# First full version of a fused pre-LayerNorm layer: folded latent attention and a Hadamard-folded gated FFN on hand-written semaphore queues

A Trainium2 kernel in raw Bass, reviewed for correctness before it was run.

## The reference

~~~python
import numpy as np
import jax
import jax.numpy as jnp
def _softmax(x, axis=-1):
    return jax.nn.softmax(x, axis=axis)
def _gelu(x):
    return jax.nn.gelu(x, approximate=True)
def _silu(x):
    return jax.nn.silu(x)
def _sigmoid(x):
    return jax.nn.sigmoid(x)
def _layernorm(x, axis=-1, eps=1e-05):
    m = jnp.mean(x, axis=axis, keepdims=True)
    v = jnp.var(x, axis=axis, keepdims=True)
    return (x - m) / jnp.sqrt(v + eps)
def _scatter_add(tgt, idx, src, axis=0):
    return tgt.at[idx].add(src)
def _segment_sum(src, seg, n):
    return jax.ops.segment_sum(src, seg, n)
kernel_name = 'mk_seq_preln_d1_jaxref_r4_d8db09'
def setup_inputs(seed: int=0):
    np.random.seed(seed)
    _w = jnp.asarray
    def _L0_attn_setup():
        import jax, jax.numpy as jnp
        import numpy as np
        B, T, D_MODEL = (4, 1024, 512)
        D_LATENT = 128
        D_COMP = 64
        THETA = 10000.0
        LN_EPS = 1e-05
        def _rope_tables(seq_len: int, dim: int):
            inv_freq = 1.0 / THETA ** (jnp.arange(0, dim, 2, dtype=jnp.float32) / dim)
            freqs = jnp.arange(seq_len, dtype=jnp.float32)[:, None] * inv_freq[None, :]
            cos = jnp.concatenate([jnp.cos(freqs), jnp.cos(freqs)], axis=-1)
            sin = jnp.concatenate([jnp.sin(freqs), jnp.sin(freqs)], axis=-1)
            return (cos, sin)
        def _rotate_half(x):
            x1, x2 = jnp.split(x, 2, axis=-1)
            return jnp.concatenate([-x2, x1], axis=-1)
        key = jax.random.key(seed)
        ks = jax.random.split(key, 8)
        s = 0.02
        return {'x': jax.random.normal(ks[0], (B, T, D_MODEL), dtype=jnp.float32), 'W_to_kv': jax.random.normal(ks[1], (D_LATENT, D_MODEL), dtype=jnp.float32) * s, 'W_compress': jax.random.normal(ks[2], (D_COMP, D_LATENT), dtype=jnp.float32) * s, 'ln_gamma': jnp.ones((D_COMP,), dtype=jnp.float32), 'ln_beta': jnp.zeros((D_COMP,), dtype=jnp.float32), 'W_q_comp': jax.random.normal(ks[3], (D_COMP, D_COMP), dtype=jnp.float32) * s, 'W_kv_comp': jax.random.normal(ks[4], (2 * D_COMP, D_COMP), dtype=jnp.float32) * s, 'W_comp2lat': jax.random.normal(ks[5], (D_LATENT, D_COMP), dtype=jnp.float32) * s, 'W_out_res': jnp.zeros((D_MODEL, D_LATENT), dtype=jnp.float32), 'b_out_res': jnp.zeros((D_MODEL,), dtype=jnp.float32)}
    _L0_attn_in = _L0_attn_setup()
    def _L0_ffn_setup():
        import jax, jax.numpy as jnp
        import numpy as np
        B, S, D, H = (4, 512, 512, 2048)
        def fwht(x):
            orig_shape = x.shape
            n = orig_shape[-1]
            x = x.reshape(-1, n)
            h = 1
            while h < n:
                xb = x.reshape(-1, n // (2 * h), 2, h)
                a = xb[:, :, 0, :]
                b = xb[:, :, 1, :]
                x = jnp.stack([a + b, a - b], axis=2).reshape(-1, n)
                h *= 2
            scale = jnp.asarray(1.0 / np.sqrt(n), dtype=x.dtype)
            return (x * scale).reshape(orig_shape)
        key = jax.random.key(seed)
        kx, k1, k2, k3 = jax.random.split(key, 4)
        x = jax.random.normal(kx, (B, S, D), dtype=jnp.float32)
        W1 = jax.random.normal(k1, (H, D), dtype=jnp.float32) * (1.0 / np.sqrt(D))
        W2 = jax.random.normal(k2, (D, H), dtype=jnp.float32) * (1.0 / np.sqrt(H))
        W3 = jax.random.normal(k3, (H, D), dtype=jnp.float32) * (1.0 / np.sqrt(D))
        return {'x': x, 'W1': W1, 'W2': W2, 'W3': W3}
    _L0_ffn_in = _L0_ffn_setup()
    _d = {'L0_attn_x': _L0_attn_in['x'], 'L0_attn_W_to_kv': _L0_attn_in['W_to_kv'], 'L0_attn_W_compress': _L0_attn_in['W_compress'], 'L0_attn_ln_gamma': _L0_attn_in['ln_gamma'], 'L0_attn_ln_beta': _L0_attn_in['ln_beta'], 'L0_attn_W_q_comp': _L0_attn_in['W_q_comp'], 'L0_attn_W_kv_comp': _L0_attn_in['W_kv_comp'], 'L0_attn_W_comp2lat': _L0_attn_in['W_comp2lat'], 'L0_attn_W_out_res': _L0_attn_in['W_out_res'], 'L0_attn_b_out_res': _L0_attn_in['b_out_res'], 'L0_ffn_W1': _L0_ffn_in['W1'], 'L0_ffn_W2': _L0_ffn_in['W2'], 'L0_ffn_W3': _L0_ffn_in['W3']}
    _x0 = _d['L0_attn_x']
    _d['L0_attn_x'] = jax.random.normal(jax.random.fold_in(jax.random.key(seed), 1), (8, 1024, 512), dtype=_x0.dtype)
    del _x0
    return _d
def reference(L0_attn_x, L0_attn_W_to_kv, L0_attn_W_compress, L0_attn_ln_gamma, L0_attn_ln_beta, L0_attn_W_q_comp, L0_attn_W_kv_comp, L0_attn_W_comp2lat, L0_attn_W_out_res, L0_attn_b_out_res, L0_ffn_W1, L0_ffn_W2, L0_ffn_W3):
    def _L0_attn_ref(x, W_to_kv, W_compress, ln_gamma, ln_beta, W_q_comp, W_kv_comp, W_comp2lat, W_out_res, b_out_res):
        import jax, jax.numpy as jnp
        import numpy as np
        B, T, D_MODEL = (4, 1024, 512)
        D_LATENT = 128
        D_COMP = 64
        THETA = 10000.0
        LN_EPS = 1e-05
        def _rope_tables(seq_len: int, dim: int):
            inv_freq = 1.0 / THETA ** (jnp.arange(0, dim, 2, dtype=jnp.float32) / dim)
            freqs = jnp.arange(seq_len, dtype=jnp.float32)[:, None] * inv_freq[None, :]
            cos = jnp.concatenate([jnp.cos(freqs), jnp.cos(freqs)], axis=-1)
            sin = jnp.concatenate([jnp.sin(freqs), jnp.sin(freqs)], axis=-1)
            return (cos, sin)
        def _rotate_half(x):
            x1, x2 = jnp.split(x, 2, axis=-1)
            return jnp.concatenate([-x2, x1], axis=-1)
        Bx, Tx, _ = x.shape
        dc = W_compress.shape[0]
        kv_latent = x @ W_to_kv.T
        c = kv_latent @ W_compress.T
        mu = jnp.mean(c, axis=-1, keepdims=True)
        var = jnp.mean((c - mu) ** 2, axis=-1, keepdims=True)
        ch = (c - mu) * jax.lax.rsqrt(var + LN_EPS) * ln_gamma + ln_beta
        q = ch @ W_q_comp.T
        kv = ch @ W_kv_comp.T
        k, v = jnp.split(kv, 2, axis=-1)
        cos, sin = _rope_tables(Tx, dc)
        q = q * cos + _rotate_half(q) * sin
        k = k * cos + _rotate_half(k) * sin
        scale = 1.0 / jnp.sqrt(jnp.float32(dc))
        scores = jnp.einsum('btd,bsd->bts', q, k) * scale
        causal = jnp.tril(jnp.ones((Tx, Tx), dtype=bool))
        scores = jnp.where(causal[None], scores, jnp.float32(-1e+30))
        attn = jax.nn.softmax(scores, axis=-1)
        o = jnp.einsum('bts,bsd->btd', attn, v)
        z = o @ W_comp2lat.T
        out = z @ W_to_kv + z @ W_out_res.T + b_out_res
        return out
    def _L0_ffn_ref(x, W1, W2, W3):
        import jax, jax.numpy as jnp
        import numpy as np
        B, S, D, H = (4, 512, 512, 2048)
        def fwht(x):
            orig_shape = x.shape
            n = orig_shape[-1]
            x = x.reshape(-1, n)
            h = 1
            while h < n:
                xb = x.reshape(-1, n // (2 * h), 2, h)
                a = xb[:, :, 0, :]
                b = xb[:, :, 1, :]
                x = jnp.stack([a + b, a - b], axis=2).reshape(-1, n)
                h *= 2
            scale = jnp.asarray(1.0 / np.sqrt(n), dtype=x.dtype)
            return (x * scale).reshape(orig_shape)
        up_gate = jnp.einsum('bsd,hd->bsh', x, W1)
        up_lin = jnp.einsum('bsd,hd->bsh', x, W3)
        hidden = jax.nn.silu(up_gate) * up_lin
        hidden = fwht(hidden)
        out = jnp.einsum('bsh,dh->bsd', hidden, W2)
        return out
    x = L0_attn_x
    x = x + _L0_attn_ref(_layernorm(x, axis=-1), L0_attn_W_to_kv, L0_attn_W_compress, L0_attn_ln_gamma, L0_attn_ln_beta, L0_attn_W_q_comp, L0_attn_W_kv_comp, L0_attn_W_comp2lat, L0_attn_W_out_res, L0_attn_b_out_res)
    x = x + _L0_ffn_ref(_layernorm(x, axis=-1), L0_ffn_W1, L0_ffn_W2, L0_ffn_W3)
    return x
_drawn_inputs = setup_inputs
def setup_inputs(seed=0):
    import zlib
    import numpy as np
    out = dict(_drawn_inputs(seed))
    spreads = {'L0_attn_ln_gamma': (1.0, 0.6),
     'L0_attn_ln_beta': (0.0, 0.8),
     'L0_attn_W_out_res': (0.0, 0.8),
     'L0_attn_b_out_res': (0.0, 0.8)}
    factors = {'L0_attn_W_to_kv': 8.0,
     'L0_attn_W_compress': 8.0,
     'L0_attn_W_q_comp': 8.0,
     'L0_attn_W_kv_comp': 8.0,
     'L0_attn_W_comp2lat': 8.0}
    for name, (base, spread) in spreads.items():
        noise = np.random.default_rng([zlib.crc32(name.encode()), seed]).standard_normal(out[name].shape)
        drawn = base * np.exp(spread * noise) if base else spread * noise
        out[name] = jnp.asarray(drawn.astype(out[name].dtype))
    for name, factor in factors.items():
        out[name] = (out[name] * factor).astype(out[name].dtype)
    return out
~~~

## The kernel

A first version; none has passed the check yet.

The kernel computes the whole layer in sixteen chunks of 512 tokens. It folds LayerNorm centring, gamma, beta and the output projections into small weights, and folds the Walsh-Hadamard transform into W2. Operands are split into high and low parts in float32r or float16 to keep accuracy at fast matmul rates. A `Program` class queues instructions per engine and turns recorded dependencies into semaphore waits. Weight preparation is interleaved with the first chunk's attention, and each later chunk's attention is interleaved with the previous chunk's FFN.

~~~python
from contextlib import ExitStack
import numpy as np
import concourse.bass as bass
from concourse import mybir
F32 = mybir.dt.float32
F32R = mybir.dt.float32r
F16 = mybir.dt.float16
BF16 = mybir.dt.bfloat16
I32 = mybir.dt.int32
ALU = mybir.AluOpType
ACT = mybir.ActivationFunctionType
AX = mybir.AxisListType
NC = 16
NH = 16
EPS = 1e-5
WTK, WCT, WQ, WK, WV, WCL, WOR, GB, BIAS, NSM = 0, 512, 576, 640, 704, 832, 896, 1408, 1410, 1922
HAD, IDN, IDD, MSK, NCST = 0, 128, 256, 320, 576
class Program:
    ENG = ("tensor", "vector", "scalar", "gpsimd", "sync")
    def __init__(self, nc, ctx):
        self.nc, self.ctx = nc, ctx
        self.queue = {e: [] for e in self.ENG}
        self.sems, self.count = {}, {}
    def sem(self, name):
        if name not in self.sems:
            self.sems[name] = self.ctx.enter_context(self.nc.semaphore(name))
            self.count[name] = 0
        return self.sems[name]
    def put(self, eng, fn, waits, sem, by=1):
        self.sem(sem)
        self.count[sem] += by
        self.queue[eng].append((fn, [w for w in waits if w is not None], sem, by))
        return sem, self.count[sem]
    def play(self, eng_name, eng):
        seen = {}
        for fn, waits, sem, by in self.queue[eng_name]:
            for s, v in waits:
                if seen.get(s, 0) < v:
                    eng.wait_ge(self.sems[s], v)
                    seen[s] = v
            fn(eng).then_inc(self.sems[sem], by)
def build_kernel(nc, x, xT, w13, w2, small, cst, tab, out):
    with ExitStack() as ctx:
        P = Program(nc, ctx)
        def sb(name, shape, dt):
            return ctx.enter_context(nc.sbuf_tensor(name, shape, dt))
        WA = sb("WA", [128, NH * 2048], F16)
        W2 = sb("W2s", [128, NH, 2, 512], F16)
        ring = sb("ring", [128, 8, 512], F32)
        xnT = [sb(f"xnT{i}", [128, 2, 4, 512], F16) for i in range(2)]
        sil = sb("sil", [128, 512], F32)
        hd = sb("hd", [128, 512], F32)
        hT = sb("hT", [128, 2, 2, 512], F16)
        cosT = sb("cosT", [128, 1024], F32)
        sinT = sb("sinT", [128, 1024], F32)
        Q = sb("Q", [128, 512], F32R)
        Kh = sb("Kh", [128, 1024], F32R)
        Kl = sb("Kl", [128, 1024], F32R)
        V = sb("V", [128, 8, 128], F16)
        xraw = sb("xraw", [128, 2, 512], F32)
        xh = sb("xh", [128, 512], F32R)
        xl = sb("xl", [128, 512], F32R)
        VT = sb("VT", [128, 512], F32R)
        xs = sb("xs", [128, 512], F32)
        xnp = sb("xnp", [128, 2, 512], F16)
        PB = sb("PB", [128, 1024], F32)
        Ph = sb("Ph", [128, 1024], F16)
        Pl = sb("Pl", [128, 1024], F16)
        PT = sb("PT", [128, 2, 1024], F16)
        oh = sb("oh", [128, 128], F32R)
        ol = sb("ol", [128, 128], F32R)
        Mh = sb("Mh", [128, 512], F32R)
        Ml = sb("Ml", [128, 512], F32R)
        bb = sb("bb", [128, 512], F32)
        Wc = sb("Wc", [128, 4, 128], F32R)
        Wph = sb("Wph", [128, 4, 128], F32R)
        Wpl = sb("Wpl", [128, 4, 128], F32R)
        cs = sb("cst_s", [128, NCST], F32)
        id16 = sb("id16", [128, 128], F16)
        idbf = sb("idbf", [128, 128], BF16)
        one1 = sb("one1", [128, 1], BF16)
        srow = sb("srow", [128, 2, 2048], BF16)
        st = sb("st", [128, 160], F32)
        sti = sb("sti", [128, 160], I32)
        afs = sb("afs", [128, 80], F32)
        pbias = sb("pbias", [128, 4], F32)
        sbf = sb("sbf", [128, 32], BF16)
        xTc = xs
        wsm = xnT[1][:, :, :, :].rearrange("p a b c -> p (a b c)").bitcast(F32)
        Fw = WA[:, :].bitcast(F32)
        F0, F1 = Fw[:, 0:8192], Fw[:, 8192:16384]
        XY = ctx.enter_context(nc.psum_tensor("XY", [128, 1024], F32))
        PG = ctx.enter_context(nc.psum_tensor("PG", [128, 512], F32))
        PU = ctx.enter_context(nc.psum_tensor("PU", [128, 512], F32))
        PD = ctx.enter_context(nc.psum_tensor("PD", [128, 4, 512], F32))
        X, Y = XY[:, 0:512], XY[:, 512:1024]
        X16, Y16 = X.bitcast(F16), Y.bitcast(F16)
        had, idn = cs[:, HAD:HAD + 128], cs[:, IDN:IDN + 128]
        idd, msk = cs[:, IDD:IDD + 64], cs[:, MSK:MSK + 256]
        gam, bet = wsm[:, GB:GB + 1], wsm[:, GB + 1:GB + 2]
        def mm(parts, waits, sem="pe"):
            def go(e):
                for o, l, r, a, z in parts:
                    last = e.matmul(o, l, r, start=a, stop=z)
                return last
            return P.put("tensor", go, waits, sem)
        def tr(parts, ident, waits, sem="pe"):
            def go(e):
                for o, i in parts:
                    last = e.transpose(o, i, ident)
                return last
            return P.put("tensor", go, waits, sem)
        def act(o, i, func, waits, sem="act", **kw):
            return P.put("scalar", lambda e: e.activation(o, i, func, **kw), waits, sem)
        def tt(o, a, b, op, waits, sem="dve", eng="vector"):
            return P.put(eng, lambda e: e.tensor_tensor(o, a, b, op), waits, sem)
        def ts(o, a, s1, s2, op0, op1, waits, sem="dve"):
            if op1 is None:
                return P.put("vector", lambda e: e.tensor_scalar(o, a, s1, None, op0), waits, sem)
            return P.put("vector", lambda e: e.tensor_scalar(o, a, s1, s2, op0, op1), waits, sem)
        def stt(o, a, s, b, op0, op1, waits, sem="dve"):
            return P.put("vector", lambda e: e.scalar_tensor_tensor(o, a, s, b, op0, op1), waits, sem)
        def red(o, i, op, waits, sem="dve", **kw):
            return P.put("vector", lambda e: e.tensor_reduce(o, i, AX.X, op, **kw), waits, sem)
        def dma(o, i, waits, sem):
            return P.put("sync", lambda e: e.dma_start(o, i), waits, sem, 16)
        def rsqrt(v, y, t, ti, waits):
            k = ts(ti, v.bitcast(I32), 1, None, ALU.logical_shift_right, None, waits)
            k = ts(y.bitcast(I32), ti, -1.0, 1597463007.0, ALU.mult, ALU.add, [k])
            for _ in range(4):
                k = tt(t, y, y, ALU.mult, [k])
                k = tt(t, t, v, ALU.mult, [k])
                k = ts(t, t, -0.5, 1.5, ALU.mult, ALU.add, [k])
                k = tt(y, y, t, ALU.mult, [k])
            return k
        T = {}
        k_sm = dma(wsm[:, 0:NSM], small, [], "d_small")
        k_cst = dma(cs[:, :], cst, [], "d_cst")
        k_tab = [dma(t[:, :], tab[i], [], f"d_tab{i}") for i, t in enumerate((cosT, sinT))]
        def load_x(n):
            for t in range(4):
                r = (n % 2) * 4 + t
                w = [T["store", n - 2, t]] if n >= 2 else ([T["wp", NH - 1]] if n == 1 else [])
                T["x", n, t] = dma(ring[:, r, :], x[(n * 4 + t) * 128:(n * 4 + t + 1) * 128, :], w, f"d_x{r}")
        def load_xT(n, k):
            w = [T["xl", n, k - 2]] if k >= 2 else ([T["xl", n - 1, k + 2]] if n else [])
            T["xT", n, k] = dma(xraw[:, k % 2, :], xT[n, :, k, :], w, f"d_xT{k % 2}")
        load_xT(0, 0)
        load_xT(0, 1)
        load_x(0)
        for q in range(4):
            T["w2", q] = dma(F0[:, q * 2048:(q + 1) * 2048], w2[:, q * 2048:(q + 1) * 2048], [], f"d_w2{q}")
        k_i16 = act(id16[:, :], idn, ACT.Copy, [k_cst])
        k_ibf = act(idbf[:, :], idn, ACT.Copy, [k_cst])
        k_one = P.put("gpsimd", lambda e: e.memset(one1[:, :], 1.0), [], "pool")
        def small_weights():
            m1, m2 = st[:, 0:1], st[:, 1:2]
            k1 = red(m1, wsm[:, WTK:WTK + 512], ALU.add, [k_sm])
            k1 = ts(m1, m1, 1.0 / 512, None, ALU.mult, None, [k1])
            kt = ts(PB[:, 0:512], wsm[:, WTK:WTK + 512], m1, None, ALU.subtract, None, [k1])
            k2 = red(m2, wsm[:, WCT:WCT + 64], ALU.add, [k_sm])
            k2 = ts(m2, m2, 1.0 / 64, None, ALU.mult, None, [k2])
            kc = ts(PB[:, 512:576], wsm[:, WCT:WCT + 64], m2, None, ALU.subtract, None, [k2])
            km = mm([(X[:, k * 64:(k + 1) * 64], PB[:, k * 128:(k + 1) * 128], PB[:, 512:576], True, True)
                     for k in range(4)], [kt, kc])
            xv = X[:, 0:256].rearrange("p (k c) -> p k c", k=4)
            kh = P.put("vector", lambda e: e.tensor_copy(Wc[:, :, 0:64], xv), [km], "dve")
            T["Wc"] = tt(Wc[:, :, 64:128], xv, Wc[:, :, 0:64].bitcast(F32), ALU.subtract, [kh])
            wf = PB[:, 0:512].rearrange("p (i c) -> p i c", i=4)
            ks = [km]
            for i, base in ((0, WQ), (2, WK)):
                for h in range(2):
                    src = wsm[:, base:base + 64]
                    ks.append(ts(wf[:, i, h * 64:h * 64 + 64], src, 1.0, None, ALU.mult, None, [k_sm, km]))
                    ks.append(ts(wf[:, i + 1, h * 64:h * 64 + 32], src[:, 32:64], -1.0, None, ALU.mult, None, [km]))
                    ks.append(ts(wf[:, i + 1, h * 64 + 32:h * 64 + 64], src[:, 0:32], 1.0, None, ALU.mult, None, [km]))
            kb = mm([(Y[:, i:i + 1], wf[0:64, i, :], bet[0:64, :], True, True) for i in range(4)], [ks[-1]])
            T["pbias"] = P.put("vector", lambda e: e.tensor_copy(pbias[:, :], Y[:, 0:4]), [kb], "dve")
            wg = xs[:, :].rearrange("p (i c) -> p i c", i=4)
            kg = ts(wg, wf, gam, None, ALU.mult, None, [ks[-1]])
            kh = P.put("vector", lambda e: e.tensor_copy(Wph[:, :, :], wg), [kg], "dve")
            T["Wp"] = tt(Wpl[:, :, :], wg, Wph[:, :, :].bitcast(F32), ALU.subtract, [kh])
            ka = tt(PB[:, 512:1024], wsm[:, WTK:WTK + 512], wsm[:, WOR:WOR + 512], ALU.add, [k_sm, km])
            k1 = mm([(Y[0:64, :], wsm[:, WCL:WCL + 64], PB[:, 512:1024], True, True)], [ka, T["pbias"]])
            k1 = P.put("vector", lambda e: e.tensor_copy(PB[0:64, 0:512], Y[0:64, :]), [k1, T["Wp"], kb], "dve")
            k1 = mm([(X, wsm[0:64, WV:WV + 128], PB[0:64, 0:512], True, True)], [k1, T["Wc"]])
            kM = P.put("vector", lambda e: e.tensor_copy(PB[:, 512:1024], X), [k1], "dve")
            kb = mm([(Y, bet[0:64, :].broadcast_to([64, 128]), PB[0:64, 512:1024], True, True)], [kM, k1])
            T["bb"] = tt(bb[:, :], Y, wsm[:, BIAS:BIAS + 512], ALU.add, [kb])
            kg = ts(PB[:, 0:512], PB[:, 512:1024], gam, None, ALU.mult, None, [kM])
            kh = P.put("vector", lambda e: e.tensor_copy(Mh[:, :], PB[:, 0:512]), [kg], "dve")
            T["M"] = tt(Ml[:, :], PB[:, 0:512], Mh[:, :].bitcast(F32), ALU.subtract, [kh])
        def attention(n):
            c, first = n % 2, n == 0
            pos = c * 512
            steps = []
            def stats():
                load_x(n)
            def xstats():
                for t in range(4):
                    r = (n % 2) * 4 + t
                    k = P.put("vector", lambda e, t=t, r=r: e.bn_stats(st[:, 8 + 6 * t:14 + 6 * t], ring[:, r, :]),
                              [T["x", n, t]], "dve")
                    T["xs1", n, t] = k
                for t in range(4):
                    r = (n % 2) * 4 + t
                    k = P.put("vector", lambda e, t=t: e.bn_aggr(st[:, 32 + 2 * t:34 + 2 * t], st[:, 8 + 6 * t:14 + 6 * t]),
                              [T["xs1", n, t]], "dve")
                    T["xb", n, t] = tt(ring[:, r, :], ring[:, r, :], bb[:, :], ALU.add,
                                       [T["xs1", n, t], T["bb"]], "pool", "gpsimd")
                T["xst", n] = k
            def conv(k):
                def go():
                    w = [T["xT", n, k], T["cp", n, k - 1] if k else T.get(("cp", n - 1, 3))]
                    T["xh", n, k] = act(xh[:, :], xraw[:, k % 2, :], ACT.Copy, w)
                    T["xl", n, k] = tt(xl[:, :], xraw[:, k % 2, :], xh[:, :].bitcast(F32), ALU.subtract,
                                       [T["xh", n, k], w[1]])
                    if k < 2:
                        load_xT(n, k + 2)
                return go
            def cproj(k):
                def go():
                    T["cp", n, k] = mm([(X, Wc[:, k, :], xh[:, :], k == 0, False),
                                        (X, Wc[:, k, :], xl[:, :], False, k == 3)],
                                       [T["xl", n, k], T["Wc"], T.get("Xfree")])
                return go
            def latent():
                T["cT"] = act(xTc[:, :], X, ACT.Copy, [T["cp", n, 3], T.get("xsfree"), T.get("Wp")])
                T["Xfree"] = T["cT"]
            def latent2():
                T["ct"] = mm([(Y[:, t * 64:t * 64 + 64], xTc[:, t * 128:(t + 1) * 128], idd, True, True)
                              for t in range(4)], [T["cT"], T.get("Yfree"), k_cst])
            def norm1():
                c0, c1 = PB[:, 0:256], PB[:, 256:512]
                c3 = c0.rearrange("p (t c) -> p t c", t=4)
                k0 = P.put("vector", lambda e: e.tensor_copy(c0, Y[:, 0:256]), [T["ct"], T.get("PBfree"), T.get("M")], "dve")
                T["Yfree"] = k0
                k = tt(c1, c0, c0, ALU.mult, [k0])
                k = red(st[:, 40:44], c1.rearrange("p (t c) -> p t c", t=4), ALU.add, [k])
                var = st[:, 32:40].rearrange("p (t c) -> p t c", t=4)[:, :, 1]
                k2 = ts(st[:, 44:48], var, EPS, EPS * EPS, ALU.mult, ALU.add, [T["xst", n]])
                k = stt(st[:, 48:52], st[:, 40:44], 1.0 / 64, st[:, 44:48], ALU.mult, ALU.add, [k, k2])
                k = rsqrt(st[:, 48:52], st[:, 52:56], st[:, 56:60], sti[:, 0:4], [k])
                k = ts(st[:, 52:56], st[:, 52:56], 256.0, None, ALU.mult, None, [k])
                cn = c1.rearrange("p (t c) -> p t c", t=4)
                k = tt(cn, c3, st[:, 52:56].unsqueeze(2).broadcast_to([128, 4, 64]), ALU.mult, [k])
                vh, vl = V[:, 4 * c:4 * c + 4, 0:64], V[:, 4 * c:4 * c + 4, 64:128]
                k = P.put("vector", lambda e: e.tensor_copy(vh, cn), [k, T.get("PVlast")], "dve")
                T["V", n] = tt(vl, cn, vh, ALU.subtract, [k])
            def vT():
                k = tr([(X16[:, t * 128:(t + 1) * 128], V[:, 4 * c + t, :]) for t in range(4)], id16[:, :],
                       [T["V", n], T["Xfree"], k_i16])
                T["VT"] = act(VT[:, :], X16[:, 0:512], ACT.Copy, [k, T.get("VTfree")], scale=1.0 / 256)
                T["Xfree"] = T["VT"]
            def proj(i):
                def go():
                    T["pj", i] = mm([(X, Wph[:, i, :], VT[:, :], True, False), (X, Wpl[:, i, :], VT[:, :], False, True),
                                     (Y, Wph[:, i + 1, :], VT[:, :], True, False), (Y, Wpl[:, i + 1, :], VT[:, :], False, True)],
                                    [T["VT"], T["Xfree"], T["Yfree"], T["Wp"]])
                    T["VTfree"] = T["pj", i]
                    a, b = PB[:, 0:512], PB[:, 512:1024]
                    ka = stt(a, X, pbias[:, i:i + 1], cosT[:, pos:pos + 512], ALU.add, ALU.mult,
                             [T["pj", i], T["V", n], T.get("rope"), T["pbias"], k_tab[0]])
                    T["Xfree"] = ka
                    kb = stt(b, Y, pbias[:, i + 1:i + 2], sinT[:, pos:pos + 512], ALU.add, ALU.mult,
                             [T["pj", i], T.get("rope"), T.get("PBfree"), k_tab[1]])
                    T["Yfree"] = kb
                    k = tt(a, a, b, ALU.add, [ka, kb])
                    if i == 0:
                        kq = act(Q[:, :], a, ACT.Copy, [k, T.get("Qfree")])
                        T["Q"] = tt(Q[64:128, :], a[64:128, :], Q[64:128, :].bitcast(F32), ALU.subtract, [kq])
                    else:
                        kk = act(Kh[:, pos:pos + 512], a, ACT.Copy, [k, T.get("Qfree")])
                        T["K"] = tt(Kl[:, pos:pos + 512], a, Kh[:, pos:pos + 512].bitcast(F32), ALU.subtract, [kk])
                    T["rope"] = T["Q"] if i == 0 else T["K"]
                return go
            def tile(ti):
                t, ns = ti % 4, ti + 1
                W = max(256, ns * 128)
                r = (n % 2) * 4 + t
                q = Q[:, t * 128:(t + 1) * 128]
                c_ = 64 + 8 * (ti % 2)
                nmax, rsum, rinv = st[:, c_:c_ + 1], st[:, c_ + 1:c_ + 2], st[:, c_ + 2:c_ + 3]
                def scores():
                    parts = []
                    for a in range(0, W, 512):
                        z = min(W, a + 512)
                        if z - a < 256:
                            z = a + 256
                        parts += [(XY[:, a:z], q, Kh[:, a:z], True, False), (XY[:, a:z], q, Kl[:, a:z], False, True)]
                    w = [T["Q"], T["K"], T["Xfree"]] + ([T["Yfree"]] if W > 512 else [])
                    k = mm(parts, w)
                    T["Qfree"] = k
                    d = (ns - 1) * 128
                    k = tt(XY[:, d:d + 128], XY[:, d:d + 128], msk[:, 0:128], ALU.add, [k])
                    k = red(rsum, XY[:, 0:ns * 128], ALU.max, [k, T.get(("rinv", ti % 2))])
                    T["nmax"] = ts(nmax, rsum, -0.125, None, ALU.mult, None, [k, T.get(("exp", ti % 2))])
                def exps():
                    w = ns * 128
                    k = P.put("scalar", lambda e: e.activation(PB[:, 0:w], XY[:, 0:w], ACT.Exp, bias=nmax, scale=0.125,
                                                               accum_out=rsum), [T["nmax"], T.get("Pl"), T["rope"]], "act")
                    T["exp", ti % 2] = k
                    T["Xfree"] = k
                    if w > 512:
                        T["Yfree"] = k
                    T["Ph"] = act(Ph[:, 0:w], PB[:, 0:w], ACT.Copy, [k, T.get("Tlast")], scale=4096.0)
                def low():
                    w = ns * 128
                    T["Pl"] = stt(Pl[:, 0:w], PB[:, 0:w], 4096.0, Ph[:, 0:w], ALU.mult, ALU.subtract, [T["Ph"], T.get("Tlast")])
                    T["PBfree"] = T["Pl"]
                    k = ts(rinv, rsum, float(2 ** 20), None, ALU.mult, None, [T["exp", ti % 2], T.get(("x2", ti % 2))])
                    T["rinv", ti % 2] = P.put("vector", lambda e: e.reciprocal(rinv, rinv), [k], "dve")
                def trans(g):
                    s0, s1 = 4 * g, min(ns, 4 * g + 4)
                    m = s1 - s0
                    k = tr([(Y16[:, (h * m + s) * 128:(h * m + s + 1) * 128], (Ph, Pl)[h][:, (s0 + s) * 128:(s0 + s + 1) * 128])
                            for h in range(2) for s in range(m)], id16[:, :], [T["Pl"], T["Yfree"]])
                    T["Tlast"] = k
                    k = act(PT[:, g, 0:2 * m * 128], Y16[:, 0:2 * m * 128], ACT.Copy, [k, T.get(("PVg", g))])
                    T["Yfree"] = T["PT", g] = k
                def pv(g):
                    s0, s1 = 4 * g, min(ns, 4 * g + 4)
                    m = s1 - s0
                    parts = [(X[:, 0:128], V[:, s0 + s, :], PT[:, g, (h * m + s) * 128:(h * m + s + 1) * 128],
                              s0 + s == 0 and h == 0, s0 + s == ns - 1 and h == 1)
                             for s in range(m) for h in range(2)]
                    k = mm(parts, [T["PT", g], T["Xfree"]])
                    T["PVg", g] = T["PVlast"] = k
                    if s1 == ns:
                        k = P.put("vector", lambda e: e.tensor_copy(oh[:, :], X[:, 0:128]), [k, T.get("opm")], "dve")
                        T["o"] = T["Xfree"] = tt(ol[:, :], X[:, 0:128], oh[:, :].bitcast(F32), ALU.subtract, [k])
                def outp():
                    T["opm"] = k = mm([(Y, oh[:, :], Mh[:, :], True, False), (Y, oh[:, :], Ml[:, :], False, False),
                                       (Y, ol[:, :], Mh[:, :], False, True)], [T["o"], T["Yfree"], T["M"]])
                    xt = ring[:, r, :]
                    k = stt(xt, Y, rinv, xt, ALU.mult, ALU.add, [k, T["rinv", ti % 2], T["xb", n, t]])
                    T["x2", ti % 2] = T["Yfree"] = k
                    k = P.put("vector", lambda e: e.bn_stats(st[:, 80:86], xt), [k], "dve")
                    k = P.put("vector", lambda e: e.bn_aggr(st[:, 86:88], st[:, 80:86]), [k], "dve")
                    k = ts(st[:, 88:89], st[:, 87:88], EPS, None, ALU.add, None, [k])
                    k = rsqrt(st[:, 88:89], st[:, 89:90], st[:, 90:91], sti[:, 8:9], [k])
                    k = ts(st[:, 89:90], st[:, 89:90], 1024.0, None, ALU.mult, None, [k])
                    k = ts(xs[:, :], xt, st[:, 86:87], st[:, 89:90], ALU.subtract, ALU.mult, [k, T.get("xh16"), T["ct"]])
                    T["xh16"] = act(xnp[:, 0, :], xs[:, :], ACT.Copy, [k, T.get("XT")])
                    T["xn16"] = tt(xnp[:, 1, :], xs[:, :], xnp[:, 0, :], ALU.subtract, [T["xh16"], T.get("XT")])
                    T["xsfree"] = T["xn16"]
                def xtr():
                    T["XT"] = k = tr([(X16[:, (h * 4 + j) * 128:(h * 4 + j + 1) * 128], xnp[:, h, j * 128:(j + 1) * 128])
                                      for h in range(2) for j in range(4)], id16[:, :], [T["xn16"], T["Xfree"]])
                    k = act(xnT[n % 2][:, :, :, t * 128:(t + 1) * 128], X16.rearrange("p (h j c) -> p h j c", h=2, j=4),
                            ACT.Copy, [k, T.get(("Uend", n - 2))] + ([T["bb"], T["M"], T["pbias"]] if n == 1 else []))
                    T["Xfree"] = T["xn", n, t] = k
                out_ = [scores, exps, low, lambda: trans(0)]
                if ns > 4:
                    out_ += [lambda: (pv(0), trans(1)), lambda: pv(1)]
                else:
                    out_ += [lambda: pv(0)]
                return out_ + [outp, xtr]
            if n:
                steps.append(lambda: (stats(), load_xT(n, 0), load_xT(n, 1)))
            steps.append(xstats)
            steps.append(conv(0))
            for k in range(4):
                steps.append(lambda k=k: (cproj(k)(), conv(k + 1)() if k < 3 else None))
            steps += [latent, latent2, norm1, vT, proj(0), proj(2)]
            for ti in range(4 * c, 4 * c + 4):
                steps += tile(ti)
            return steps
        def butterfly(s, q):
            h = 1 << s
            src, dst = (F0, F1) if s % 2 == 0 else (F1, F0)
            a = src.rearrange("p (g two h n) -> p g two h n", two=2, h=h, n=512)
            b = dst.rearrange("p (g two h n) -> p g two h n", two=2, h=h, n=512)
            pairs = [(g, i) for g in range(8 // h) for i in range(h)]
            w = [T["w2", i] for i in range(4)] if s == 0 else [T["bf", s - 1]]
            for g, i in pairs[2 * q:2 * q + 2]:
                u, v = a[:, g, 0, i, :], a[:, g, 1, i, :]
                tt(b[:, g, 0, i, :], u, v, ALU.add, w)
                k = tt(b[:, g, 1, i, :], u, v, ALU.subtract, w)
            if q == 3:
                T["bf", s] = k
        def norms(h):
            b = h % 2
            raw = ring[:, 4 + 2 * b:6 + 2 * b, :].rearrange("p a c -> p (a c)")
            k = dma(raw, w13[:, h, :], [T.get(("sq", h - 2))], f"d_w{b}")
            sq = (Ph, Pl)[b][:, :].bitcast(BF16)
            T["sq", h] = k = act(sq, raw, ACT.Square, [k, T.get(("nm", h - 2)), T.get("Tlast")])
            T["nm", h] = mm([(PG[:, i * 16 + h:i * 16 + h + 1], sq[:, i * 128:(i + 1) * 128], one1[:, :], True, True)
                             for i in range(8)], [k, k_one])
        def scales():
            n2, e, s = st[:, 96:128], sti[:, 16:48], sti[:, 48:80]
            v = PG[:, 0:128].rearrange("p (w k h) -> p w h k", w=2, k=4)
            k = red(n2.rearrange("p (w h) -> p w h", w=2), v, ALU.add, [T["nm", NH - 1]])
            T["PGfree"] = k
            k = ts(n2, n2, 1e-30, 1e30, ALU.max, ALU.min, [k])
            k = ts(e, n2.bitcast(I32), 23, None, ALU.logical_shift_right, None, [k])
            k = ts(e, e, 1.0, None, ALU.add, None, [k])
            ke = ts(e, e, 1, None, ALU.logical_shift_right, None, [k])
            def power(dst, src, mul, add, waits):
                k = ts(s[:, 0:src.shape[1]], src, mul, add, ALU.mult, ALU.add, waits)
                return ts(dst.bitcast(I32), s[:, 0:src.shape[1]], 23, None, ALU.logical_shift_left, None, [k])
            s1 = st[:, 128:160]
            k = power(s1, e, -1.0, 204.0, [ke])
            kb = P.put("vector", lambda e_: e_.tensor_copy(sbf[:, :], s1), [k], "dve")
            k = power(afs[:, 0:16], e[:, 0:16], 1.0, 40.0, [kb])
            k = power(afs[:, 16:32], e[:, 0:16], -1.0, 172.0, [k])
            k = tt(e[:, 0:16], e[:, 0:16], e[:, 16:32], ALU.add, [k])
            k = power(afs[:, 32:48], e[:, 0:16], 1.0, -5.0, [k])
            T["sc"] = ts(afs[:, 32:48], afs[:, 32:48], float(np.float32(1.0 / np.sqrt(2048))), None, ALU.mult, None, [k])
            for w in range(2):
                for j in range(4):
                    k = mm([(PD[:, j, i * 128:(i + 1) * 128], sbf[:, w * 16 + j * 4 + i:w * 16 + j * 4 + i + 1].broadcast_to([128, 128]),
                             idbf[:, :], True, True) for i in range(4)], [kb, T.get("srow"), k_ibf])
                k = act(srow[:, w, :], PD[:, :, :].rearrange("p a b -> p (a b)"), ACT.Copy, [k])
                T["srow"] = k
        def fwht(j):
            b = (PG, PU)[j % 2]
            k = mm([(b[:, :], had, F0[:, j * 512:(j + 1) * 512], True, True)], [T["bf", 3], T.get(("fe", j - 2)), T["PGfree"]])
            T["fm", j] = k
            T["fe", j] = k = act(F1[:, j * 512:(j + 1) * 512], b[:, :], ACT.Copy, [k, T["sc"]], scale=afs[:, 32 + j:33 + j])
            T["mx", j] = red(afs[:, 48 + j:49 + j], F1[:, j * 512:(j + 1) * 512], ALU.max, [k], apply_absolute_value=True)
        def scale2():
            g, gi = st[:, 4:5], sti[:, 12:13]
            k = red(g, afs[:, 48:64], ALU.max, [T["mx", NH - 1]])
            k = P.put("gpsimd", lambda e: e.partition_all_reduce(st[:, 5:6], g, 128, bass.bass_isa.ReduceOp.max), [k], "pool")
            k = ts(st[:, 5:6], st[:, 5:6], 1e-30, None, ALU.max, None, [k])
            k = ts(gi, st[:, 5:6].bitcast(I32), 23, None, ALU.logical_shift_right, None, [k])
            k = ts(sti[:, 13:14], gi, -1.0, 268.0, ALU.mult, ALU.add, [k])
            k = ts(afs[:, 64:65].bitcast(I32), sti[:, 13:14], 23, None, ALU.logical_shift_left, None, [k])
            k = ts(sti[:, 14:15], gi, 1.0, -14.0, ALU.mult, ALU.add, [k])
            T["s2"] = ts(afs[:, 65:66].bitcast(I32), sti[:, 14:15], 23, None, ALU.logical_shift_left, None, [k])
        def split2(j):
            f = F1[:, j * 512:(j + 1) * 512]
            k = act(W2[:, j, 0, :], f, ACT.Copy, [T["s2"]], scale=afs[:, 64:65])
            T["W2", j] = stt(W2[:, j, 1, :], f, afs[:, 64:65], W2[:, j, 0, :], ALU.mult, ALU.subtract, [k])
        def wprep(h):
            b = h % 2
            raw = ring[:, 4 + 2 * b:6 + 2 * b, :].rearrange("p a c -> p (a c)")
            free = T["fm", NH - 1] if h < 8 else T["W2", NH - 1]
            k = dma(raw, w13[:, h, :], [T["wp", h - 2] if h >= 2 else T["sq", NH - 1]], f"d_w{b}")
            for w in range(2):
                rv = raw[:, w * 512:(w + 1) * 512].rearrange("p (k c) -> p k c", k=4)
                sv = srow[:, w, h * 128:(h + 1) * 128].unsqueeze(1).broadcast_to([128, 4, 128])
                k1 = tt(rv, rv, sv, ALU.mult, [k, T["srow"]])
                d = WA[:, h * 2048 + w * 1024:h * 2048 + (w + 1) * 1024]
                k2 = act(d[:, 0:512], raw[:, w * 512:(w + 1) * 512], ACT.Copy, [k1, free])
                T["wp", h] = tt(d[:, 512:1024], raw[:, w * 512:(w + 1) * 512], d[:, 0:512], ALU.subtract, [k2, free])
        def product(bank, n, h, w, waits, sem):
            base = h * 2048 + w * 1024
            parts = []
            for k in range(4):
                wh = WA[:, base + k * 128:base + (k + 1) * 128]
                wl = WA[:, base + 512 + k * 128:base + 512 + (k + 1) * 128]
                xa, xb_ = xnT[n % 2][:, 0, k, :], xnT[n % 2][:, 1, k, :]
                parts += [(bank[:, :], wh, xa, k == 0, False), (bank[:, :], wh, xb_, False, False),
                          (bank[:, :], wl, xa, False, k == 3)]
            return mm(parts, waits, sem)
        def gate(n, h):
            w = [T["xn", n, t] for t in range(4)] + ([T["wp", h]] if n == 0 else [])
            T["G"] = product(PG, n, h, 0, w + [T.get("silu"), T["fe", NH - 2]], "g")
            T["silu"] = act(sil[:, :], PG[:, :], ACT.Silu, [T["G"], T.get("hd")], "silu", scale=afs[:, h:h + 1])
        def up(n, h):
            b = h % 2
            T["U"] = product(PU, n, h, 1, [T.get("hd"), T["fe", NH - 1]], "u")
            if h == NH - 1:
                T["Uend", n] = T["U"]
            T["hd"] = stt(hd[:, :], PU[:, :], afs[:, 16 + h:17 + h], sil[:, :], ALU.mult, ALU.mult,
                          [T["U"], T["silu"], T.get("hi")], "hd")
            T["hi"] = act(hT[:, b, 0, :], hd[:, :], ACT.Copy, [T["hd"], T.get(("D", b))], "hi")
            T["lo", b] = tt(hT[:, b, 1, :], hd[:, :], hT[:, b, 0, :], ALU.subtract, [T["hi"], T.get(("D", b))], "lo")
        def down(n, h):
            b = h % 2
            parts = []
            for t in range(4):
                a, z = hT[:, b, 0, t * 128:(t + 1) * 128], hT[:, b, 1, t * 128:(t + 1) * 128]
                parts += [(PD[:, t, :], a, W2[:, h, 0, :], h == 0, False), (PD[:, t, :], a, W2[:, h, 1, :], False, False),
                          (PD[:, t, :], z, W2[:, h, 0, :], False, h == NH - 1)]
            w = [T["lo", b], T["srow"]] + ([T["W2", h]] if n == 0 else []) + ([T["ev", n - 1]] if n and h == 0 else [])
            T["D", b] = mm(parts, w, "d")
        def finish(n):
            for t in range(4):
                r = (n % 2) * 4 + t
                T["ev", n] = stt(ring[:, r, :], PD[:, t, :], afs[:, 65:66], ring[:, r, :], ALU.mult, ALU.add,
                                 [T["D", (NH - 1) % 2]], "ev")
                T["store", n, t] = dma(out[(n * 4 + t) * 128:(n * 4 + t + 1) * 128, :], ring[:, r, :], [T["ev", n]], f"d_o{r}")
        small_weights()
        prep = [lambda s=s, q=q: butterfly(s, q) for s in range(4) for q in range(4)]
        prep += []
        side = [lambda h=h: norms(h) for h in range(NH)] + [scales]
        a0 = attention(0)
        main = list(a0)
        lead = []
        for i in range(max(len(prep), len(side))):
            if i < len(side):
                lead.append(side[i])
            if i < len(prep):
                lead.append(prep[i])
        lead += [lambda j=j: fwht(j) for j in range(NH)] + [scale2]
        lead += [lambda j=j: split2(j) for j in range(4)] + [lambda h=h: wprep(h) for h in range(2)]
        done = 0
        for i, f in enumerate(main):
            f()
            upto = (i + 1) * len(lead) // len(main)
            while done < upto:
                lead[done]()
                done += 1
        for n in range(NC):
            todo = []
            if n == 0:
                late = [lambda j=j: split2(j) for j in range(4, NH)]
                for h in range(2, NH):
                    todo.append(lambda h=h: [g() for g in (late[2 * (h - 2):2 * (h - 1)] + [lambda: wprep(h)])])
            if n + 1 < NC:
                todo += attention(n + 1)
            slot, used = 0, 0
            def fill():
                nonlocal slot, used
                slot += 1
                skip = 2 if n else 0
                upto = -(-(slot - skip) * len(todo) // (3 * NH - 1 - skip))
                while used < min(upto, len(todo)):
                    todo[used]()
                    used += 1
            for h in range(NH):
                gate(n, h)
                fill()
                up(n, h)
                fill()
                if h:
                    down(n, h - 1)
                elif n:
                    down(n - 1, NH - 1)
                    finish(n - 1)
                if h < NH - 1:
                    fill()
            while used < len(todo):
                todo[used]()
                used += 1
        down(NC - 1, NH - 1)
        finish(NC - 1)
        ends = [T["store", n, t] for n in (NC - 2, NC - 1) for t in range(4)]
        block = ctx.enter_context(nc.Block())
        @block.sync
        def _(eng):
            P.play("sync", eng)
            for s, v in ends:
                eng.wait_ge(P.sems[s], v)
        @block.tensor
        def _(eng):
            P.play("tensor", eng)
        @block.vector
        def _(eng):
            P.play("vector", eng)
        @block.scalar
        def _(eng):
            P.play("scalar", eng)
        @block.gpsimd
        def _(eng):
            P.play("gpsimd", eng)
def constants():
    i = np.arange(128)
    bits = np.array([bin(v).count("1") for v in range(128)])
    had = np.where(bits[i[:, None] & i[None, :]] % 2, -1.0, 1.0)
    two = np.concatenate([np.eye(64), np.eye(64)], 0)
    mask = np.where(np.arange(256)[None, :] <= i[:, None], 0.0, -1e30)
    cst = np.concatenate([had, np.eye(128), two, mask], 1).astype(np.float32)
    inv = np.float32(1) / (10000.0 ** (np.arange(0, 64, 2) / 64)).astype(np.float32)
    ang = (np.arange(1024, dtype=np.float32)[:, None] * inv[None, :]).T.astype(np.float64)
    ang = np.concatenate([ang] * 4, 0)
    return cst, np.stack([np.cos(ang), np.sin(ang)]).astype(np.float32)
def kernel(L0_attn_x, L0_attn_W_to_kv, L0_attn_W_compress, L0_attn_ln_gamma, L0_attn_ln_beta, L0_attn_W_q_comp,
           L0_attn_W_kv_comp, L0_attn_W_comp2lat, L0_attn_W_out_res, L0_attn_b_out_res, L0_ffn_W1, L0_ffn_W2, L0_ffn_W3):
    import concourse.bacc as bacc
    from concourse.bass_utils import run_bass_kernel_spmd
    a = np.asarray
    x = a(L0_attn_x).reshape(NC * 512, 512)
    xT = x.reshape(NC, 512, 4, 128).transpose(0, 3, 2, 1)
    w13 = np.stack([a(w).reshape(NH, 128, 4, 128).transpose(3, 0, 2, 1) for w in (L0_ffn_W1, L0_ffn_W3)], 2)
    w13 = w13.reshape(128, NH, 1024)
    w2 = a(L0_ffn_W2).T.reshape(NH, 128, 512).transpose(1, 0, 2).reshape(128, NH * 512)
    twice = lambda m: np.concatenate([m, m], 0)
    kv = a(L0_attn_W_kv_comp)
    wv = kv[64:128]
    col = lambda v: twice(a(v)[:, None])
    small = np.concatenate([
        a(L0_attn_W_to_kv), a(L0_attn_W_compress).T, twice(a(L0_attn_W_q_comp).T), twice(kv[0:64].T),
        twice(np.concatenate([wv, wv], 1)), a(L0_attn_W_comp2lat), a(L0_attn_W_out_res).T,
        col(L0_attn_ln_gamma), col(L0_attn_ln_beta), np.broadcast_to(a(L0_attn_b_out_res)[None, :], (128, 512))], 1)
    cst, tab = constants()
    arrays = {"x": x, "xT": xT, "w13": w13, "w2": w2, "small": small, "cst": cst, "tab": tab}
    arrays = {k: np.ascontiguousarray(v) for k, v in arrays.items()}
    nc = bacc.Bacc("TRN2", target_bir_lowering=False, num_devices=1)
    aps = {k: nc.dram_tensor(k, v.shape, mybir.dt.from_np(v.dtype), kind="ExternalInput").ap() for k, v in arrays.items()}
    out = nc.dram_tensor("out", (NC * 512, 512), F32, kind="ExternalOutput").ap()
    build_kernel(nc, out=out, **aps)
    r = run_bass_kernel_spmd(nc, [arrays], core_ids=[0])
    return r.results[0]["out"].reshape(8, 1024, 512)
~~~

## The check

The check is the build for the chip, then a run in the instruction-level simulator with its race detector on. The run must end, and the outputs must be finite and agree with the reference within bounds. The ways it can end:

A. it passes
B. a data race: two accesses to the same memory (SBUF, PSUM or DRAM) that nothing orders, a PSUM bank conflict among them
C. a semaphore race: a wait that different increments can meet, or an increment or clear that is not ordered with a wait and can change what the wait sees
D. deadlock or hang: instructions wait on each other for ever, whether the build finds the cycle, the simulator stops, or the run times out
E. NaN or inf turns up in an output or on the way
F. wrong values: finite, but they differ from the reference by more than the check allows
G. a read of memory that was never written or still holds another tile's data, or an access out of bounds
H. the build refuses the kernel: no space, an operand or instruction that the hardware rules do not allow, or a check of the builder such as low-precision accumulation
I. the chip stops the program with an error

## The review, before the run

**Least trusted place: `Ph` and `Pl`, shared by `norms` and the attention tiles.** `norms(h)` uses them as scratch: `sq = (Ph, Pl)[b][:, :].bitcast(BF16)`. ScalarE writes all 1024 columns and the TensorE `nm` matmuls read them. The tiles write `Ph` (ScalarE, `exps`) and `Pl` (VectorE, `low`), and `trans` reads both. This is safe only if the phases do not overlap or wait on each other.

They do overlap. For n=0, `main` has 12 + 4·7 = 40 steps. `lead` has 33 + 16 + 1 + 4 + 2 = 56 items, with `norms(h)` at index 2h. With `upto = (i + 1) * len(lead) // len(main)`:
- After step 12 (`scores` of tile 0), upto is 18, so `norms(8)` has been queued and uses `Ph`.
- After step 13 (`exps`), upto is 19: `norms(9)` uses `Pl`.
- After step 14 (`low`), upto is 21: `norms(10)` uses `Ph`.
- Step 15 is `trans(0)`.

The waits do not cover this:
- `T["Ph"]` waits on the exponential and `T.get("Tlast")`, which is None. The exponential reaches back only to `scores`, which precedes `nm` 8 on TensorE. So the ScalarE write of `Ph` and `nm` 8's read of it are unordered.
- `T["Pl"]` waits on `T["Ph"]` and the same None. `sq` 9 follows `Ph` on ScalarE. VectorE's write of `Pl` is therefore unordered against `sq` 9's write and `nm` 9's read.
- `sq` 10 waits on its DMA, `nm` 8 and `Tlast` (None). Nothing orders it after `low`'s read of `Ph`.

The values would be lost as well. `nm` 10 waits for `sq` 10 and precedes `trans(0)` on TensorE, so the transposes read squared weights where probabilities should be. `norms(14)` repeats the overwrite after `exps` of tile 1, since its `Tlast` names tile 0's transposes.

**Deadlock.** Every wait names a value from an earlier `put`, so build order is a valid execution order. No cycle is possible.

**Semaphores.** Each compute semaphore has one producing engine. DMA semaphores are reused only after the earlier transfer was consumed: `d_w{b}` through `sq` h-2 or `wp` h-2, `d_xT` through `xl`, `d_x{r}` through the store. Safe.

**Ring slots.** `norms` and `wprep` use slots 4–7. `load_x(1)` waits on `T["wp", NH - 1]`. Safe.

**`xnT[1]` as `wsm`.** 1922 of 2048 floats are used. The first overwrite waits on `bb`, `M` and `pbias`, which cover all readers. Safe.

**`WA` as F0/F1.** Four butterfly stages end in F0. `wprep` waits on `fm` 15 for h<8 and on `W2` 15 for h≥8. The late `split2` calls finish at h=7, so the key exists. Safe.

**PSUM.** XY takes 2 banks, PG 1, PU 1 and PD 4, which is exactly 8. In `attention`, `Xfree` and `Yfree` follow every evacuation of X and Y. Repeated `start=True` on separate columns of one bank is harmless: the Trainium skill's page "PSUM — Partial Sum Buffer" states that only written bits are cleared, and none of those columns accumulates.

**Capacity.** The buffers sum to about 212,416 bytes per partition. The Trainium skill's page "SBUF — State Buffer" leaves about 208 KiB, or 212,992 bytes. It fits by a few hundred bytes, so a refusal is possible but unlikely.

**Uninitialised reads.** The 256-column minimum in `scores` reads K columns 640–767 for tile 4. `proj(2)` has already written 512–1023. Safe.

**Numerics.** LayerNorm folding, with `EPS*var + EPS²` inside the second root, is right. So are the rotated weights, beta carried through rows that sum to one, and the integer-seeded rsqrt with four Newton steps. The fp16 ranges (256, 4096 and 1024 scales) hold.

**Build rules.** Float32r operands are written by compute instructions with that dtype. No VectorE instruction takes two PSUM inputs. Partition starts match in the `Q[64:128]` subtraction. `partition_all_reduce` and `Silu` are the less certain calls.

Chances: A 2%, B 83%, C 1%, D 1%, E 1%, F 4%, G 1%, H 6%, I 1%.
Forecast: B.

## The result

The version failed with a data race.

~~~text
RaceCondition: Single-core race (core 0)
WRITE(Ph) without proper synchronization with prior op READ(Ph) which is PE instruction #102, but this WRITE is only synchronized with PE instructions through #101.
Prior Instruction I-632 :  PE Matmult wait:S[act]>=19 out=[dt.float32@PG_set+8:[[512, 128], [1, 1]]] in=[dt.bfloat16@one1_set:[[1, 128], [1, 1]], dt.bfloat16@Ph_set:[[1024, 128], [1, 128]]] start_tensor_calc=True stop_tensor_calc=True tile_size=(128, 128) tile_position=(0, 0) 
Current Instruction I-21516 : ACT Activation wait:S[act]>=20 out=[dt.float16@Ph_set:[[1024, 128], [1, 128]]] in=[dt.float32@PB_set:[[1024, 128], [1, 128]], 0, 4096, 0] func=ActivationFunctionType.Copy  update:S[act]++1
~~~

## The repair

A later version passed the same check. Against the failing version:

~~~diff
--- before.py
+++ after.py
@@ -383,8 +383,8 @@
             b = h % 2
             raw = ring[:, 4 + 2 * b:6 + 2 * b, :].rearrange("p a c -> p (a c)")
             k = dma(raw, w13[:, h, :], [T.get(("sq", h - 2))], f"d_w{b}")
-            sq = (Ph, Pl)[b][:, :].bitcast(BF16)
-            T["sq", h] = k = act(sq, raw, ACT.Square, [k, T.get(("nm", h - 2)), T.get("Tlast")])
+            sq = hT[:, b, :, :].rearrange("p a c -> p (a c)").bitcast(BF16)
+            T["sq", h] = k = act(sq, raw, ACT.Square, [k, T.get(("nm", h - 2))])
             T["nm", h] = mm([(PG[:, i * 16 + h:i * 16 + h + 1], sq[:, i * 128:(i + 1) * 128], one1[:, :], True, True)
                              for i in range(8)], [k, k_one])
         def scales():
@@ -465,7 +465,7 @@
             if h == NH - 1:
                 T["Uend", n] = T["U"]
             T["hd"] = stt(hd[:, :], PU[:, :], afs[:, 16 + h:17 + h], sil[:, :], ALU.mult, ALU.mult,
-                          [T["U"], T["silu"], T.get("hi")], "hd")
+                          [T["U"], T["silu"], T.get("hi"), T.get(("lo", 1 - b))], "hd")
             T["hi"] = act(hT[:, b, 0, :], hd[:, :], ACT.Copy, [T["hd"], T.get(("D", b))], "hi")
             T["lo", b] = tt(hT[:, b, 1, :], hd[:, :], hT[:, b, 0, :], ALU.subtract, [T["hi"], T.get(("D", b))], "lo")
         def down(n, h):
~~~

## Which parts matter

Each of these was run through the same check:

- only the part of the repair at lines 386 to 387 (from `sq = (Ph, Pl)[b][:, :].bitcast(BF16)`) of the failing version: failed with a data race ("RaceCondition: Single-core race (core 0) / WRITE(hd) without proper synchronization with prior op READ(hd) which is DVE instruction #604, but this WRITE is only synchronized with DVE instructions through #603. / Prior Instruction I-14881 : DVE TensorTensor wait:S[d]>=14 out=[dt.float16@hT_set+1536:[[2048, 128], [1, 512]]] in=[dt.float32@hd_set:[[512, 128], [1, 512]], dt.float16@hT_set+1024:[[2048, 128], [1, 512]]] op=AluOpType.subtract  update:S[lo]++1")
- only the part of the repair at lines 468 to 468 (from `[T["U"], T["silu"], T.get("hi")], "hd")`) of the failing version: failed with a data race, as before

## Why

**The fault.** `norms` borrows the attention tiles' probability buffers as scratch: `sq = (Ph, Pl)[b][:, :].bitcast(BF16)`. For chunk 0 both run in the same interleaved stretch of code, and the waits do not keep them apart.

The message fixes the trip. The prior matmul writes `PG_set+8`, and `norms` writes column `i * 16 + h`, so it is i = 0, h = 8. The current activation writes 128 columns of `Ph` with scale 4096. That is `exps` with `w = ns * 128` = 128, which is tile 0.

`main` has 40 steps and `lead` has 56 entries. `scores` of tile 0 is step 12, and 13·56//40 = 18, so `norms(8)` at lead index 16 is queued directly after it. TensorE has then issued:

- small weights, 11
- `norms` 0 to 7, 64
- `cproj`, 8
- `latent2`, 4
- `vT`, 4
- `proj`, 8
- `scores`, 2

The sum is 101, so the first `nm` 8 matmul is #102.

The write of `Ph` waits only on the exponential (`S[act]>=20`) and on `T.get("Tlast")`, which is still None. The exponential reaches TensorE through `nmax`, the maximum and the mask add, and these lead back to `scores`, #101. `nm` 8 lies one instruction beyond that.

By the same count, `norms(9)` is queued after `exps` and `norms(10)` after `low`, both before `trans(0)`. `sq` 10 overwrites `Ph`, and `nm` 10 waits for it ahead of the transposes on TensorE. No run reported this pair.

**The repair.** Lines 386 to 387 move the squares to `hT` and drop the `Tlast` wait, which served only the old sharing. This removes the conflict and does not merely silence the check.

`hT` is idle at that time. Its first FFN write, `hi`, follows `hd`, which follows `U`, which waits on `T["fe", NH - 1]`. Each `fe` follows an `fm` that waits on `T["PGfree"]`, and that reduction waits on `T["nm", NH - 1]`. The run with this part alone no longer reported `Ph`.

**A second race.** That same run failed on `hd`. The prior instruction writes `hT_set+1536`, the low half for b = 1, and waits `S[d]>=14`. In chunk 0, `up(0, h)` waits on the count h − 1, so this is h = 15.

The next write of `hd` is in `up(1, 0)`. It waits on `U`, `silu` and `hi`, and none of them follows `lo` of h = 15. The last `down` ahead of `U` on TensorE waited for `lo` of h = 14.

Nothing on VectorE lies between the two. The last `fill` after `up(0, 15)` queues one step: `todo` has 14 + 45 = 59 entries, and slot 46 already reached 58. That step is `xtr`, which has no VectorE work. The first `fill` of chunk 1 queues nothing, because of `skip`.

In other trips interleaved VectorE work with its own waits can close the gap; in chunk 15 `todo` is empty, so no such attention work is there to close it. This is read from the code and was not run as a comparison.

Line 468 adds `T.get(("lo", 1 - b))`. This is the preceding trip's `lo`, also across the chunk boundary (h = 15 to h = 0). It makes the missing order real. Alone it left the failure as before, so both parts are needed, each for its own race.

**Not settled.** Keeping `Ph` and `Pl` with added waits, and dropping the `Tlast` wait separately, were not run.

## On a chip

The `Ph` fault can do harm on a chip: in code order ScalarE overwrites tile 0's `Ph` with `sq` 10, and TensorE's transposes come after `nm` 10, which waits for that overwrite, so the transposes of `Ph` would read squared weights. If `low` had read the right `Ph` before that, tile 0's attention would be wrong; if `low` read the overwritten `Ph`, its subtraction would largely make up for it. This rests on the kernel's code and on the in-order ScalarE queue and matmul order given in the Trainium skill's page "PSUM — Partial Sum Buffer"; no chip run is shown. For `hd`, a later write after an earlier read on the same VectorE, nothing shown settles whether a chip would go wrong.

## The review in hindsight

The review was right in both letter and place. The deciding step was counting `main` against `lead` (40 and 56) and finding `norms(8)` queued right after `scores` of tile 0. It then followed the wait: "The exponential reaches back only to `scores`, which precedes `nm` 8 on TensorE." The tool reported exactly this pair.

It has one real gap. `hd` is never examined: the review goes over ring slots, `WA`, `xnT[1]` and PSUM, but not the FFN scratch. `hd` has two readers, `hi` on ScalarE and `lo` on VectorE, while its next writer waits on `[T["U"], T["silu"], T.get("hi")]` only. Listing the readers of `hd` against that list would have shown that `lo` is missing. At the reported boundary, from chunk 0 to chunk 1, no other VectorE work lies between, and in chunk 15, where `todo` is empty, no interleaved attention work covers it either. The forecast did not depend on this, but a repair of the reported pair alone still failed, as the run of lines 386 to 387 shows.

## What to carry to other kernels

When a preparation phase borrows a buffer from the main phase and the two are interleaved, count the interleaving out and check each write against the earlier reads and writes of the other phase, and each read against the write it needs; a wait fetched with `T.get` is empty until its first producer has been queued. For every scratch buffer, list all its readers and require the next writer to be ordered after each, directly or through a wait that reaches back to it, readers on the writer's own engine included. Check the boundaries between outer trips separately, because work in between may supply an order there only by luck. A checker that stops at the first race can hide a second one.
